# A change to a kernel

A Trainium2 kernel in raw Bass. Each change is traced through the code before it is run; then its result is given, and at the end why.

## The inputs

From the reference program:

~~~python
kernel_name = 'mk_hybrid_d2_jaxref_r4_1bf1d2'
~~~

The reference program's inputs, by name, type and shape:

~~~text
L0_attn_a_x: float32 [8, 512, 256]
L0_attn_a_Wq: float32 [256, 256]
L0_attn_a_Wk: float32 [256, 256]
L0_attn_a_Wv: float32 [256, 256]
L0_attn_a_Wproj: float32 [256, 256]
L0_attn_a_lq1: float32 [16]
L0_attn_a_lk1: float32 [16]
L0_attn_a_lq2: float32 [16]
L0_attn_a_lk2: float32 [16]
L0_attn_b_gamma_h: float32 [256]
L0_attn_b_wq_h: float32 [256, 512]
L0_attn_b_wkv_h: float32 [256, 1024]
L0_attn_b_wo_h: float32 [512, 256]
L0_attn_b_ln_g: float32 [256]
L0_attn_b_ln_b: float32 [256]
L0_attn_b_wqkv_l: float32 [256, 1536]
L0_attn_b_wo_l: float32 [512, 256]
L0_attn_b_rt_q: float32 [256]
L0_attn_b_rt_kv: float32 [256]
L0_ffn_router_w: float32 [256, 8]
L0_ffn_router_b: float32 [8]
L0_ffn_sw1: float32 [256, 512]
L0_ffn_sb1: float32 [512]
L0_ffn_sw2: float32 [512, 256]
L0_ffn_sb2: float32 [256]
L0_ffn_rw1: float32 [8, 256, 512]
L0_ffn_rb1: float32 [8, 512]
L0_ffn_rw2: float32 [8, 512, 256]
L0_ffn_rb2: float32 [8, 256]
L1_attn_a_W_in: float32 [1024, 256]
L1_attn_a_conv_w: float32 [512, 1, 4]
L1_attn_a_conv_b: float32 [512]
L1_attn_a_W_x: float32 [32, 512]
L1_attn_a_W_dt: float32 [16, 512]
L1_attn_a_b_dt: float32 [16]
L1_attn_a_A_log: float32 [16]
L1_attn_a_D: float32 [512]
L1_attn_a_W_out: float32 [256, 512]
L1_attn_b_Wq: float32 [256, 256]
L1_attn_b_bq: float32 [256]
L1_attn_b_Wk: float32 [256, 256]
L1_attn_b_bk: float32 [256]
L1_attn_b_Wv: float32 [256, 256]
L1_attn_b_bv: float32 [256]
L1_attn_b_Wo: float32 [256, 256]
L1_attn_b_bo: float32 [256]
L1_ffn_w_gate: float32 [704, 256]
L1_ffn_w_up: float32 [704, 256]
L1_ffn_w_down: float32 [256, 704]
~~~

## The kernel

This version passes the check below. Parts that the changes do not touch are left out, as marked.

~~~python
import math
from contextlib import ExitStack
import numpy as np
import concourse.bass as bass
from concourse import mybir
F32 = mybir.dt.float32
F32R = mybir.dt.float32r
BF16 = mybir.dt.bfloat16
U32 = mybir.dt.uint32
ALU = mybir.AluOpType
ACT = mybir.ActivationFunctionType
AX = mybir.AxisListType
P = 128
B, T, C = 8, 512, 256
# ... lines 15 to 18 left out
def bcast(ap, axis, n):
    a = ap.unsqueeze(axis)
    shape = list(a.shape)
    shape[axis] = n
# ... lines 23 to 35 left out
class Core:
    def __init__(self, nc, ctx):
        self.nc = nc
        self.res = ctx.enter_context(nc.sbuf_tensor("residual", [P, B, NT, C], F32))
        self.mv = ctx.enter_context(nc.sbuf_tensor("mean_var", [P, B, NT, 2], F32))
        self.rstd = ctx.enter_context(nc.sbuf_tensor("rstd", [P, B, NT], F32))
        self.std = ctx.enter_context(nc.sbuf_tensor("std", [P, B, NT], F32))
# ... lines 43 to 45 left out
        self.xn = ctx.enter_context(nc.sbuf_tensor("x_normed", [P, NT, C], F32))
        self.xnT = ctx.enter_context(nc.sbuf_tensor("x_normed_T", [P, KC, T], F32))
# ... lines 48 to 79 left out
DA_D = C // DA_H // 2
# ... lines 81 to 89 left out
def diff_attention(core, w, a, spill, beside, s_x, load_rows, load_tables):
    nc, ps = core.nc, core.ps
    NH = 2 * DA_H
    NS = B * NH
# ... lines 94 to 116 left out
    odd, vector_jobs, scalar_jobs, pool_jobs = (spread(x) for x in (table, vector_table, scalar_table, pool_table))
    place = {}
    for at in sorted(odd):
# ... lines 120 to 124 left out
    with own, ctx:
        def sb(name, shape, dt=F32):
            return ctx.enter_context(nc.sbuf_tensor("da_" + name, shape, dt))
        def sem(name):
            return own.named("da_" + name)
# ... lines 130 to 142 left out
        rr, t1, t2 = sb("rr", [P, 2, NT, 2]), sb("t1", [P, NT, 32]), sb("t2", [P, NT, 32])
# ... lines 144 to 148 left out
        s_mv, s_std, s_lam, s_ready, s_w, s_whi = (sem(x) for x in ("mv", "std", "lam", "ready", "w", "whi"))
        s_xn, s_raw, s_xhi, s_xlo, s_qkv, s_v, s_sq, s_sum, s_rms, s_qn, s_swap, s_rope, s_thi, s_hl = (
            sem(x) for x in ("xn", "raw", "xhi", "xlo", "qkv", "v", "sq", "sum", "rms", "qn", "swap", "rope", "thi", "hl"))
        s_s, s_e, s_tri, s_av, s_osb, s_att, s_var, s_std2, s_ln, s_outT = (
            sem(x) for x in ("s", "e", "tri", "av", "osb", "att", "var", "std2", "ln", "outT"))
        s_spill = [sem(f"spill{i}") for i in range(CHUNKS)]
        s_stack = [sem(f"stack{i}") for i in range(CHUNKS)]
        s_odd = sem("odd_filled")
        s_free = [sem(f"odd_free{i}") for i in range(NODD)]
# ... lines 158 to 161 left out
        def filled(eng, job):
            eng.wait_ge(s_odd, place[job] + 1)
        with nc.Block() as block:
            @block.sync
            def _(sp):
# ... lines 167 to 169 left out
                for b in range(B):
                    for i in range(CHUNKS):
                        n = CHUNKS * b + i
                        sp.wait_ge(s_hl, n + 1)
                        if b:
                            sp.wait_ge(s_stack[i], 32 * b)
                        for par in range(2):
                            for slot, src in enumerate((hi, lo, hi) if i % 2 == 0 else (hi, hi, lo)):
                                rows = spill[i, par, DA_D * slot:DA_D * slot + DA_D]
                                sp.dma_start(rows.rearrange("d (p t) -> (d p) t", t=T),
                                             src[64 * par:64 * par + 64, n % 2, :].bitcast(F32)).then_inc(s_spill[i], 16)
# ... lines 181 to 185 left out
            def _(pe):
# ... lines 187 to 217 left out
                def fill(job):
# ... lines 219 to 223 left out
                    if kind == "x":
                        pe.wait_ge(s_xn, b + 1)
# ... lines 226 to 274 left out
            def _(act):
# ... lines 276 to 290 left out
                def empty(job):
                    kind, b, i = job
                    bank, free = bank_of(job), free_of(job)
                    if kind in ("back", "out"):
                        return
                    filled(act, job)
                    if kind == "x":
                        if b:
                            act.wait_ge(s_xlo, b)
                        if b >= 4:
                            filled(act, ("out", b - 4, 1))
                        nc.scalar.copy(raw[:, i, :], bank).then_inc(s_raw, 1)
                        act.drain().then_inc(free, 1)
                    if kind == "qk":
                        if b == 0 and i == 0:
                            act.wait_ge(s_ready, 1)
                        if b and i == 0:
                            filled(act, ("turn", b - 1, CHUNKS - 1))
                        nc.scalar.copy(qk[:, i, :], bank).then_inc(s_qkv, 1)
                        act.drain().then_inc(free, 1)
                    if kind == "v":
                        if b >= 2 and i == 0:
                            act.wait_ge(s_av, DA_H * (b - 1))
                        nc.scalar.copy(vx[b % 2][:, 2 * i:2 * i + 2, :, 0:32],
                                       bank.rearrange("p (t h d) -> p t h d", t=2, d=32)).then_inc(s_v, 1)
                        act.drain().then_inc(free, 1)
                    if kind == "turn":
                        n = CHUNKS * b + i
                        if n >= 2:
                            act.wait_ge(s_spill[(n - 2) % CHUNKS], 96 * ((n - 2) // CHUNKS + 1))
                        nc.scalar.copy(hi[:, n % 2, :], bank).then_inc(s_thi, 1)
                    if kind == "heads":
                        act.wait_ge(s_xlo, min(b + 4, B))
                        nc.scalar.copy(outT[:, i, :], bank).then_inc(s_outT, 1)
                        act.drain().then_inc(free, 1)
                def root(kind, b):
                    if kind == "row":
                        act.wait_ge(s_mv, b + 1)
                        nc.scalar.activation(core.std[:, b, :], core.mv[:, b, :, 1], ACT.Sqrt, bias=core.eps[:, :],
                                             scale=1.0).then_inc(s_std, 1)
# ... lines 331 to 356 left out
            def _(dve):
                def groups(x):
                    return x.rearrange("p (c d r) -> p c d r", d=DA_D, r=4)
                def empty(job):
                    kind, b, i = job
                    bank, free = bank_of(job), free_of(job)
                    if kind == "turn":
                        n = CHUNKS * b + i
                        dve.wait_ge(s_thi, n + 1)
                        nc.vector.tensor_tensor(lo[:, n % 2, :], bank, hi[:, n % 2, :].bitcast(F32),
                                                ALU.subtract).then_inc(s_hl, 1)
                        dve.drain().then_inc(free, 1)
                    if kind == "back":
                        r = i % 2
                        filled(dve, job)
                        sums = bank.rearrange("p (t s d) -> p t s d", t=NT, s=2)
                        nc.vector.reciprocal(rr[:, r, :, :], sums[:, :, :, 32])
                        dve.drain()
                        nc.vector.tensor_tensor(t1[:, :, :], sums[:, :, 0, 0:32], bcast(rr[:, r, :, 0], 2, 32), ALU.mult)
                        nc.vector.tensor_tensor(t2[:, :, :], sums[:, :, 1, 0:32], bcast(rr[:, r, :, 1], 2, 32),
                                                ALU.mult).then_inc(free, 1)
                        dve.drain()
                        if i == 0 and b >= 2:
                            filled(dve, ("heads", b - 2, 1))
                        nc.vector.scalar_tensor_tensor(att[:, b % 2, :, i, :], t2[:, :, :], nlam[:, :], t1[:, :, :],
                                                       ALU.mult, ALU.add)
                    if kind == "out":
                        filled(dve, job)
                        nc.vector.tensor_tensor(core.res[:, b, 2 * i:2 * i + 2, :], bank.rearrange("p (t c) -> p t c", t=2),
                                                core.res[:, b, 2 * i:2 * i + 2, :], ALU.add).then_inc(free, 1)
                        if i == 1:
                            dve.drain()
                            token_stats(core, dve, b)
# ... lines 390 to 393 left out
                def normal(b, i):
                    dve.wait_ge(s_std, b + 1)
# ... lines 396 to 474 left out
            def _(pool):
# ... lines 476 to 502 left out
                def stack(b, i):
# ... lines 504 to 507 left out
                    dst = (qT, kT)[i % 2][g]
                    for par in range(2):
                        pool.dma_start(dst[64 * par:64 * par + DA_ROWS, :, :],
                                       spill[i, par]).then_inc(s_stack[i], 16)
# ... lines 512 to 517 left out
NE, TOPK = 8, 2
# ... lines 519 to 522 left out
UNIT = T
# ... lines 524 to 527 left out
class Choice:
    def __init__(self, core, w, space, tag):
        self.core, self.ys = core, w["moe_ys"]
        self.place = space.enter_context(core.nc.sbuf_tensor(f"{tag}_place", [P, B, NT, TOPK], U32))
# ... lines 532 to 542 left out
def experts(core, w, a, tag, choice, load_next=None, shared_first=B):
    nc, ps = core.nc, core.ps
    XT_BANK, UP_BANK, ROUTE_BANK, Y_BANK = 0, 2, 5, 6
# ... lines 546 to 565 left out
    with own, ctx:
        def sb(name, shape, dt=F32):
            return ctx.enter_context(nc.sbuf_tensor(f"{tag}_" + name, shape, dt))
        def sem(name):
            return own.named(f"{tag}_" + name)
# ... lines 571 to 578 left out
        chosen, before = sb("chosen", [P, NT, NE]), sb("before", [P, NT + 1, NE])
# ... lines 580 to 595 left out
        s_std, s_norm, s_xn, s_xT, s_xraw, s_xhi, s_xlo = (sem(n) for n in ("std", "norm", "xn", "xT", "xraw", "xhi", "xlo"))
        s_lg, s_lgs, s_exp, s_wt, s_rank, s_place = (sem(n) for n in ("lg", "lgs", "exp", "wt", "rank", "place"))
        s_w1, s_w1hi, s_w1lo, s_w2, s_w2hi, s_w2lo, s_b2 = (
            sem(n) for n in ("w1", "w1hi", "w1lo", "w2", "w2hi", "w2lo", "b2"))
        s_h, s_g, s_hs, s_y, s_ysb, s_total, s_table, s_sum = (
            sem(n) for n in ("h", "g", "hs", "y", "ysb", "total", "table", "sum"))
        s_scatter = [sem(f"scatter{k}") for k in range(2)]
        s_x = [sem(f"x{k}") for k in range(2)]
        s_stored = [sem(f"stored{k}") for k in range(2)]
# ... lines 605 to 621 left out
        with nc.Block() as block:
            @block.sync
            def _(sp):
# ... lines 625 to 645 left out
                def load_b2(l):
                    if l >= 2:
                        sp.wait_ge(s_sum, 2 * (number[loads[l - 2][2]] + 1))
                    sp.dma_start(b2[:, l % 2, :], a["moe_b2"][expert_of(l), :].partition_broadcast(P)).then_inc(s_b2, 16)
# ... lines 650 to 677 left out
            def _(pe):
                def turn_tokens(i):
# ... lines 680 to 682 left out
                    else:
                        pe.wait_ge(s_xn, normal_no[i] + 1)
# ... lines 685 to 702 left out
                def ranks(b):
                    pe.wait_ge(s_wt, b + 1)
                    pe.wait_ge(s_xraw, min(b + 2, B))
                    here = ps[:, XT_BANK, 0:NT * NE]
# ... lines 707 to 755 left out
            def _(act):
                def normalise_rows(i):
# ... lines 758 to 762 left out
                    last.then_inc(s_xn, 1)
# ... lines 764 to 808 left out
            def _(dve):
# ... lines 810 to 908 left out
                def take(i):
# ... lines 910 to 918 left out
                    for half in range(2):
                        dve.wait_ge(s_y, 2 * number[i] + half + 1)
# ... lines 921 to 987 left out
LB_FC = LB_I // P
# ... lines 989 to 991 left out
LB_NI = 6 * LB_FC
# ... lines 993 to 1002 left out
def routed_attention(core, w, a, choice, rounded):
    nc, ps = core.nc, core.ps
    NS = B * LB_NI
# ... lines 1006 to 1023 left out
    odd, vector_jobs, pool_jobs, scalar_jobs = spread(table), spread(spare), spread(fill_in), spread(roots)
# ... lines 1025 to 1027 left out
    for at in sorted(odd):
# ... lines 1029 to 1033 left out
    with own, ctx:
        def sb(name, shape, dt=F32):
            return ctx.enter_context(nc.sbuf_tensor("lb_" + name, shape, dt))
        def sem(name):
            return own.named("lb_" + name)
# ... lines 1039 to 1062 left out
        s_wl = [sem(f"wl{i}") for i in range(3)]
        s_fetch, s_added, s_stats, s_root, s_scales, s_ready, s_ml, s_whi, s_wlo, s_wh = (
            sem(n) for n in ("fetch", "added", "stats", "root", "scales", "ready", "ml", "whi", "wlo", "wh"))
        s_dots, s_row, s_prow, s_rank, s_hot, s_back, s_xl, s_raw, s_xhi, s_xlo, s_hnhi, s_hn = (
            sem(n) for n in ("dots", "row", "prow", "rank", "hot", "back", "xl", "raw", "xhi", "xlo", "hnhi", "hn"))
        s_gT, s_v, s_hv, s_qk, s_hqk, s_hhhi, s_hh = (
            sem(n) for n in ("gT", "v", "hv", "qk", "hqk", "hhhi", "hh"))
        s_s, s_mx, s_e, s_r, s_p, s_t, s_pt, s_av, s_loL, s_loH = (
            sem(n) for n in ("s", "mx", "e", "r", "p", "t", "pt", "av", "loL", "loH"))
        s_fin, s_fq, s_fout = sem("f4_in"), sem("f4_q"), sem("f4_out")
        s_odd = sem("odd_filled")
        s_free = [sem(f"odd_free{i}") for i in range(2)]
# ... lines 1075 to 1080 left out
        def filled(eng, job):
            eng.wait_ge(s_odd, place[job] + 1)
        with nc.Block() as block:
            @block.sync
            def _(sp):
# ... lines 1086 to 1089 left out
                for n, (src, dst, size) in enumerate(pieces):
# ... lines 1091 to 1094 left out
                    sp.dma_start(dst, fx[:, 0, 0:size]).then_inc(s_fout, 16)
                sp.wait_ge(s_fout, 16 * len(pieces))
            @block.tensor
            def _(pe):
                def scores(n):
                    b, m, kind, i, par = of(n)
# ... lines 1101 to 1132 left out
                def values(p):
                    b, m, kind, i, par = of(2 * p)
                    chunk, half = LB_FC * b + m, m // 2
                    pe.wait_ge(s_pt, 2 * p + 2)
                    if kind == "light" and i == 0:
                        pe.wait_ge(s_v, 6 * b + 3 * half + 3)
                        if chunk:
                            pe.wait_ge(s_loL, chunk)
                    if kind == "heavy":
                        pe.wait_ge(s_hv, 2 * b + half + 1)
# ... lines 1143 to 1251 left out
            def _(act):
# ... lines 1253 to 1264 left out
                def empty(job):
# ... lines 1266 to 1317 left out
                    if kind == "v":
                        half, t0 = i // 3, 2 * (i % 3)
                        tiles = min(2, LB_KT - t0)
                        if b and i % 3 == 0:
                            act.wait_ge(s_av, 3 * (LB_FC * (b - 1) + 2 * half + 1) + 2)
# ... lines 1323 to 1365 left out
            def _(dve):
# ... lines 1367 to 1385 left out
                def empty(job):
                    kind, b, i = job
                    bank = bank_of(job)
                    free = s_free[place[job] % 2]
                    if kind == "hh":
                        dve.wait_ge(s_hhhi, b + 1)
                        nc.vector.tensor_tensor(hh[1][:, :, :], bank.rearrange("p (t c) -> p t c", t=LB_ST),
                                                hh[0][:, :, :].bitcast(F32), ALU.subtract).then_inc(s_hh, 1)
                        dve.drain().then_inc(free, 1)
                    if kind == "y":
                        filled(dve, job)
                        nc.vector.tensor_tensor(core.res[:, b, 2 * i:2 * i + 2, :], bank.rearrange("p (t c) -> p t c", t=2),
                                                core.res[:, b, 2 * i:2 * i + 2, :], ALU.add).then_inc(free, 1)
                        if i == 1:
                            dve.drain()
                            token_stats(core, dve, b)
# ... lines 1402 to 1564 left out
MB_LV = 7
def state_space(core, w, choice):
    nc, ps = core.nc, core.ps
    SLOTS = 3 * NT
    NODD, PAIR_BANK, STATE_BANK, Y_BANK = 3, 3, 5, 6
# ... lines 1570 to 1584 left out
    odd, vector_jobs, scalar_jobs, pool_jobs = (spread(x) for x in (table, vector_table, scalar_table, pool_table))
# ... lines 1586 to 1590 left out
    with own, ctx:
        def sb(name, shape, dt=F32):
            return ctx.enter_context(nc.sbuf_tensor("mb_" + name, shape, dt))
        def sem(name):
            return own.named("mb_" + name)
# ... lines 1596 to 1607 left out
        s_A, s_odd, s_xn, s_xnT, s_xi, s_gz, s_cv, s_u, s_dbc, s_dt, s_bb, s_cc, s_ut, s_cd, s_bst, s_yT, s_res = (
            sem(x) for x in ("A", "odd_filled", "xn", "xnT", "xi", "gz", "cv", "u", "dbc", "dt", "bb", "cc", "ut", "cd",
                             "bst", "yT", "res"))
        s_ln, s_delta, s_dB, s_dA, s_cdp, s_bs, s_cf, s_cfv, s_cfa = (
            sem(x) for x in ("ln", "delta", "dB", "dA", "cdp", "bs", "cf", "cfv", "cfa"))
        s_fetch, s_added, s_stats, s_root, s_shift = (sem(x) for x in ("fetch", "added", "stats", "root", "shift"))
        s_p, s_mm, s_m, s_hp, s_h, s_yp, s_yr, s_y = (sem(x) for x in ("p", "mm", "m", "hp", "h", "yp", "yr", "y"))
# ... lines 1615 to 1618 left out
        def filled(eng, job):
            eng.wait_ge(s_odd, place[job] + 1)
        def emptied(eng, job):
            kind, b, i = job
            done, n = empty_by[kind]
            eng.wait_ge(done, n * b + i + 1)
        with nc.Block() as block:
            @block.tensor
            def _(pe):
# ... lines 1628 to 1660 left out
                def fill(job):
# ... lines 1662 to 1665 left out
                    if kind == "x":
                        pe.wait_ge(s_xn, b + 1)
# ... lines 1668 to 1670 left out
                    if kind == "xi":
                        pe.wait_ge(s_xnT, KC * (b + 1))
# ... lines 1673 to 1726 left out
            def _(act):
                def empty(job):
# ... lines 1729 to 1733 left out
                    if kind == "x":
                        nc.scalar.copy(core.xnT[:, i, :], bank).then_inc(s_xnT, 1)
# ... lines 1736 to 1796 left out
                def normal(b, i):
# ... lines 1798 to 1803 left out
                    last.then_inc(s_xn, 1)
# ... lines 1805 to 1814 left out
            def _(dve):
# ... lines 1816 to 1823 left out
                def scale(b, i):
# ... lines 1825 to 1827 left out
                    if b:
                        dve.wait_ge(s_xn, b)
# ... lines 1830 to 1879 left out
                def empty(job):
                    kind, b, i = job
                    bank = bank_of(job)
                    if kind == "cd":
                        filled(dve, job)
                        nc.vector.tensor_copy(cd[:, b % 2, :], bank[:, 0:NT]).then_inc(s_cd, 1)
                    if kind == "out":
                        filled(dve, job)
                        pair_of = slice(2 * i, 2 * i + 2)
                        nc.vector.tensor_tensor(core.res[:, b, pair_of, :], bank.rearrange("p (t c) -> p t c", t=2),
                                                core.res[:, b, pair_of, :], ALU.add).then_inc(s_res, 1)
                        if i == 1:
                            dve.drain()
                            token_stats(core, dve, b)
                            dve.drain()
                def tile_pairs(b, i):
                    n = NT * b + i
                    dve.wait_ge(s_p, n + 1)
                    here = ps[:, PAIR_BANK:PAIR_BANK + 2, :].rearrange("p a (l t) -> p (a l) t", t=P)[:, 0:MB_LV, :]
                    nc.vector.tensor_tensor(mm[:, :, :], here, w["mb_pairs"][:, :, :], ALU.mult).then_inc(s_mm, 1)
# ... lines 1900 to 1993 left out
def fp4_weights(core, w):
# ... lines 1995 to 1997 left out
    with own, ctx:
        def sem(name):
            return own.named("fw_" + name)
        s_tr, s_cp = sem("tr"), sem("cp")
        kinds = (("f4_wg", "f4_gT"), ("f4_wu", "f4_uT"), ("f4_wd", "f4_dT"))
        with nc.Block() as block:
            @block.tensor
            def _(pe):
                done = 0
                pe.wait_ge(core.loaded["f4"], core.loads["f4"])
                for k, (key, _) in enumerate(kinds):
                    rows = F4_IC if k < 2 else KC
# ... lines 2010 to 2047 left out
class FeedForward:
    def __init__(self, core, w, ctx, own, tag, tiles, turned_outside):
# ... lines 2050 to 2052 left out
        self.rstd = core.rstd[:, :, :].rearrange("p b t -> p (b t)").unsqueeze(2)
        self.both, self.xT, self.sc, self.inv, self.v, self.m, self.sg, self.hT, self.shift = tiles
        self.h, self.xn = self.both[:, :, 0:F4_I], self.both[:, :, F4_I:F4_W]
        self.outside = 2 if turned_outside else 0
        (self.s_q, self.s_xTp, self.s_xT, self.s_gu, self.s_sg, self.s_h, self.s_hTp, self.s_hT, self.s_y, self.s_res,
         self.s_std, self.s_shift, self.s_xn, self.s_rows, self.s_pad) = (
            own.named(f"{tag}_{n}") for n in ("q", "xTp", "xT", "gu", "sg", "h", "hTp", "hT", "y", "res", "std", "shift",
                                              "xn", "rows", "pad"))
    @staticmethod
    def tiles(core, ctx, tag):
        def sb(name, shape):
            return ctx.enter_context(core.nc.sbuf_tensor(tag + name, shape, F32))
# ... lines 2065 to 2081 left out
    def turn_x(self, pe, t, k):
# ... lines 2083 to 2086 left out
        for c in range(KC):
            last = nc.tensor.transpose(ps[:, 4, c * P:(c + 1) * P], self.xn[:, k, c * P:(c + 1) * P],
                                       self.core.ident[:, :])
        last.then_inc(self.s_xTp, 1)
    def gate_up(self, pe, t, k):
# ... lines 2092 to 2095 left out
        for key, c0, size, bank, at in (("f4_gT", 0, 512, 0, 0), ("f4_gT", 512, 192, 1, 0),
                                        ("f4_uT", 0, 320, 1, 192), ("f4_uT", 320, 384, 2, 0)):
            for c in range(KC):
                last = nc.tensor.matmul(ps[:, bank, at:at + size], self.xT[:, k, c, :], w[key][:, c, c0:c0 + size],
# ... lines 2100 to 2125 left out
    def roots(self, act, b0, b1):
        core = self.core
        self.nc.scalar.activation(core.std[:, b0:b1, :], core.mv[:, b0:b1, :, 1], ACT.Sqrt, bias=core.eps[:, :],
                                  scale=1.0).then_inc(self.s_std, 1)
    def normalised(self, act, t, k):
        if not self.known(t, 2 + self.outside):
            act.wait_ge(self.s_xTp, t - 1 - self.outside)
        self.nc.scalar.activation(self.xn[:, k, :], self.res[:, t, :], ACT.Identity, bias=self.shift[:, t, :],
                                  scale=self.rstd[:, t, :]).then_inc(self.s_xn, 1)
# ... lines 2135 to 2162 left out
    def scales(self, dve, b0, b1, part):
        core, nc = self.core, self.nc
        dve.wait_ge(self.s_std, part)
        nc.vector.reciprocal(core.rstd[:, b0:b1, :], core.std[:, b0:b1, :])
        dve.drain()
        t0, t1 = b0 * NT, b1 * NT
        nc.vector.scalar_tensor_tensor(self.shift[:, t0:t1, :], self.mv[:, t0:t1, 0:1], -1.0, self.rstd[:, t0:t1, :],
# ... lines 2170 to 2174 left out
    def rounded_x(self, dve, t):
        dve.drain()
        dve.wait_ge(self.s_xn, t + 1)
# ... lines 2178 to 2184 left out
    def statistics(self, dve, t):
# ... lines 2186 to 2191 left out
        nc.vector.tensor_copy(self.mv[:, t, :], core.mv1[:, 0, :]).then_inc(self.s_rows, 1)
    def dve_step(self, dve, t, k, statistics):
        dve.drain()
        if self.there(t, 2):
            dve.wait_ge(self.s_xn, t + 3)
# ... lines 2197 to 2203 left out
AB_H = 16
AB_D = C // AB_H
AB_ROWS = 48
AB_SPAN = AB_ROWS + 1
AB_RING = 3
# ... lines 2209 to 2211 left out
class Halves:
    def __init__(self, core, ctx, i):
        def sb(name, shape):
            return ctx.enter_context(core.nc.sbuf_tensor(f"ab_{name}{i}", shape, F32R))
        self.q = sb("qT", [P, 2, 4, T])
        self.k = sb("kT", [P, 4, T])
def full_attention(core, w, x, ctx, own, rings, scratch, late, first_ffn, last_ffn):
    nc, ps = core.nc, core.ps
    NP, NG, NI = AB_H // 2, AB_H // 4, AB_H * NT
    NS = B * NI
    LEAD = 37
    RING = 8
    NV = NS // 4
    MAX_BANK, EXP_BANK, SUM_BANK, ODD_BANK = 0, 3, 6, 7
    frame = {0: ("shift", 0, 1), 1: ("qk", 1, 2), 4: ("back", -1, 3), 10: ("heads", -1, 0),
             12: ("heads", -1, 1), 14: ("out", -1, 0), 16: ("shift", 0, 2), 17: ("out", -1, 1), 20: ("back", 0, 0),
             22: ("qk", 1, 3), 28: ("v", 1, 0), 30: ("v", 1, 1), 32: ("shift", 0, 3), 36: ("back", 0, 1),
             38: ("x", 2, 0), 40: ("x", 2, 1), 42: ("qk", 2, 0), 48: ("shift", 1, 0), 50: ("qk", 2, 1),
             52: ("back", 0, 2)}
    spins = {13: (1, 2), 36: (1, 3), 55: (2, 0), 61: (2, 1)}
    odd, place = {}, {}
    for f in range(-2, B + 1):
        for at, (kind, ahead, i) in sorted(frame.items()):
            b = f + ahead
            if 0 <= b < B:
                odd[f * NI + at] = (kind, b, i)
    odd[NS - 24], odd[NS - 20] = ("fx", 0, 0), ("fx", 0, 1)
    spin = {f * NI + at: (f + ahead, i) for f in range(-2, B) for at, (ahead, i) in spins.items() if 0 <= f + ahead < B}
# ... lines 2240 to 2245 stand in the diff
        def sb(name, shape, dt=F32):
            return ctx.enter_context(nc.sbuf_tensor("ab_" + name, shape, dt))
        def sem(name):
            return own.named("ab_" + name)
        qf, t1, qs, hi, lo, vx0 = scratch
        vx1, nmx, nmT, pt, osb, rr, att = late
# ... lines 2252 to 2259 stand in the diff
            sem(n) for n in ("m", "mx", "nmT", "s", "e", "av", "osb", "vx", "vset"))
        s_stack = [sem(f"stack{i}") for i in range(2)]
        s_shift = [sem(f"shift{i}") for i in range(2)]
        s_odd, s_free = sem("odd_filled"), sem("odd_free")
        spill_all, stack_all, shift_all = 16 * 6, 16 * 2, 16 * 2
        def of(n):
            b, r = divmod(n, NI)
            g, r = divmod(r, 16)
            j, i = divmod(r, 4)
            return b, g, j, 4 * g + i
        def half_of(n):
            b, g, j, h = of(n)
            return rings[(2 * b + g // 2) % AB_RING], h // 2 % 4, h % 2
        part.s_e, part.s_osb, part.s_rows, part.s_mx, part.s_std, part.s_rstd = s_e, s_osb, s_rows, s_mx, s_std, s_rstd
        def weights(eng):
            eng.wait_ge(core.loaded["ab"], core.loads["ab"])
        if True:
            def pe_slots(pe, lo, hi):
                def maxima(n):
                    b, g, qt, h = of(n)
                    half, p, par = half_of(n)
# ... lines 2281 to 2285 left out
                    nc.tensor.matmul(ps[:, MAX_BANK + n % 3, :], half.q[:, par, p, qt * P:(qt + 1) * P],
                                     half.k[:, p, :], start=True, stop=True).then_inc(s_m, 1)
                def scores(n):
                    b, g, j, h = of(n)
                    half, p, par = half_of(n)
# ... lines 2291 to 2294 left out
                    nc.tensor.matmul(ps[:, EXP_BANK + n % 3, :], half.k[:, p, j * P:(j + 1) * P],
                                     half.q[:, par, p, :], start=True, stop=True).then_inc(s_s, 1)
# ... lines 2297 to 2308 left out
                def fill(kind, b, i, half):
                    bank = ps[:, ODD_BANK, :]
                    u = place[kind, b, i]
                    if half == 0 and u:
                        pe.wait_ge(s_free, u)
                    if kind == "x":
                        pe.wait_ge(s_xn, b + 1)
                        for t in range(NT):
                            last = nc.tensor.transpose(bank[:, t * P:(t + 1) * P], core.xn[:, t, i * P:(i + 1) * P],
                                                       core.ident[:, :])
                    if kind == "qk":
                        if half == 0 and i == 0:
                            pe.wait_ge(s_xnT, 2 * b + 2)
                        ch = (i % 2) * 2 + i // 2
                        last = nc.tensor.matmul(bank, w["ab_wqk"][:, half, ch * P:(ch + 1) * P], core.xnT[:, half, :],
                                                start=(half == 0), stop=(half == 1))
                    if kind == "v":
                        for t in (2 * i, 2 * i + 1):
                            for c in range(KC):
                                last = nc.tensor.matmul(bank[:, (t % 2) * C:(t % 2 + 1) * C],
                                                        core.xnT[:, c, t * P:(t + 1) * P], w["ab_wv"][:, c, :],
                                                        start=(c == 0), stop=(c == KC - 1))
                    if kind == "fx":
                        pe.wait_ge(last_ffn.s_q, i + 1)
                        for c in range(KC):
                            last = nc.tensor.transpose(bank[:, c * P:(c + 1) * P], last_ffn.xn[:, i, c * P:(c + 1) * P],
# ... lines 2335 to 2338 left out
                    if kind == "back":
                        pe.wait_ge(s_osb, NG * b + i + 1)
# ... lines 2341 to 2343 left out
                    if kind == "heads":
                        pe.wait_ge(s_free, place["back", b, NG - 1] + 1)
# ... lines 2346 to 2348 left out
                    if kind == "out":
                        pe.wait_ge(s_free, place["heads", b, KC - 1] + 1)
                        t = 2 * i + half
                        part = bank[:, half * C:(half + 1) * C]
# ... lines 2353 to 2355 left out
                    if kind not in two_slots or half == 1:
# ... lines 2357 to 2359 left out
                for s in range(lo, hi):
                    if 0 <= s + 2 < NS:
                        scores(s + 2)
                    if 0 <= s + LEAD < NS:
# ... lines 2364 to 2366 left out
                    if s - 1 in odd and odd[s - 1][0] in two_slots:
                        fill(*odd[s - 1], 1)
                    if s in odd:
                        fill(*odd[s], 0)
                    if s == NS - 16:
                        pe.wait_ge(s_mx, NS)
                        last_ffn.gate_up(pe, 0, 0)
                    if s == NS - 5:
                        last_ffn.gate_up(pe, 1, 1)
            def act_roots(act, b0, b1):
                nc.scalar.activation(std[:, b0:b1, :], core.mv[:, b0:b1, :, 1], ACT.Sqrt, bias=core.eps[:, :],
                                     scale=1.0).then_inc(s_std, 1)
            def act_slots(act, lo, hi):
                def empty(kind, b, i):
                    bank = ps[:, ODD_BANK, :]
                    u = place[kind, b, i]
                    if kind == "x":
                        act.wait_ge(s_odd, u + 1)
                        last = nc.scalar.copy(core.xnT[:, i, :], bank)
                        last.then_inc(s_xnT, 1)
                        act.drain().then_inc(s_free, 1)
                    if kind == "qk":
                        act.wait_ge(s_odd, u + 1)
                        ch = (i % 2) * 2 + i // 2
                        if 4 * b + i >= 2:
                            act.wait_ge(s_hl, 4 * b + i - 1)
                        nc.scalar.activation(qf[:, i % 2, :], bank, ACT.Identity,
                                             bias=w["ab_bqk"][:, ch:ch + 1]).then_inc(s_qf, 1)
                        act.drain().then_inc(s_free, 1)
                    if kind == "v":
                        act.wait_ge(s_odd, u + 1)
                        nc.scalar.copy(vx[b % 2][:, 2 * i:2 * i + 2, :, 0:AB_D],
                                       bank.rearrange("p (t h d) -> p t h d", t=2, d=AB_D)).then_inc(s_vx, 1)
                        act.drain().then_inc(s_free, 1)
                    if kind == "fx":
                        act.wait_ge(s_odd, u + 1)
                        last_ffn.copy_x(act, i, i, ODD_BANK)
                        act.drain().then_inc(s_free, 1)
                    if kind == "shift":
                        act.wait_ge(s_odd, u + 1)
                        n = NG * b + i
                        if n >= 2:
                            act.wait_ge(s_shift[n % 2], shift_all * (n // 2))
                        nc.scalar.copy(nmT[:, i % 2, :], bank[0:16, 0:P]).then_inc(s_nmT, 1)
                        act.drain().then_inc(s_free, 1)
                    if kind == "heads":
                        act.wait_ge(s_odd, u + 1)
                        nc.scalar.activation(outT[:, i, :], bank, ACT.Identity,
                                             bias=w["ab_bv"][:, i:i + 1]).then_inc(s_free, 1)
                if lo == part.first_slot:
                    weights(act)
                for s in range(lo, hi):
                    if 0 <= s < NS:
                        act.wait_ge(s_s, s + 1)
                        if s >= RING:
# ... lines 2422 to 2436 stand in the diff
                    if s == NS - 31:
                        act.wait_ge(last_ffn.s_shift, 1)
                        last_ffn.normalised(act, 0, 0)
                        last_ffn.normalised(act, 1, 1)
                    if s == NS - 10:
                        last_ffn.normalised(act, 2, 0)
                    if s == NS - 12:
                        last_ffn.silu(act, 0, 0)
            def dve_scales(dve, b0, b1, count):
                dve.wait_ge(s_std, count)
                nc.vector.reciprocal(rstd[:, b0:b1, :], std[:, b0:b1, :])
                dve.drain().then_inc(s_rstd, 1)
            def dve_slots(dve, lo, hi):
                def empty(kind, b, i):
                    bank = ps[:, ODD_BANK, :]
                    u = place[kind, b, i]
                    if kind == "back":
                        dve.wait_ge(s_odd, u + 1)
                        sums = bank.rearrange("p (t h d) -> p t h d", t=NT, h=4)
                        if i == 0 and b:
                            dve.wait_ge(s_odd, place["heads", b - 1, KC - 1] + 1)
                        nc.vector.reciprocal(rr[:, :, :], sums[:, :, :, AB_D])
                        dve.drain()
                        nc.vector.tensor_tensor(att[:, :, 4 * i:4 * i + 4, :], sums[:, :, :, 0:AB_D],
                                                bcast(rr[:, :, :], 3, AB_D), ALU.mult).then_inc(s_free, 1)
                    if kind == "out":
                        dve.wait_ge(s_odd, u + 1)
                        dve.wait_ge(s_bo, b + 1)
                        nc.vector.tensor_tensor(core.res[:, b, 2 * i:2 * i + 2, :],
                                                bank.rearrange("p (t c) -> p t c", t=2),
                                                core.res[:, b, 2 * i:2 * i + 2, :], ALU.add).then_inc(s_free, 1)
                        if i == 1:
                            dve.drain()
                            token_stats(core, dve, b)
                            dve.drain().then_inc(s_rows, 1)
                def turn(b, i):
                    n = 4 * b + i
                    dve.wait_ge(s_turn[n % 2], 16 * 4 * (n // 2 + 1))
                    nc.vector.tensor_tensor(qs[:, i % 2, :], qs[:, i % 2, :], w["ab_sinT"][:, :],
                                            ALU.mult).then_inc(s_t2, 1)
                if lo == part.first_slot:
                    weights(dve)
                for s in range(lo, hi):
                    n = s + LEAD
                    if 0 <= n < NS:
                        b, g, qt, h = of(n)
                        dve.wait_ge(s_m, n + 1)
                        if n % 16 == 0 and n >= 32:
                            m = n // 16 - 2
                            dve.wait_ge(s_odd, place["shift", m // NG, m % NG] + 1)
                        col = 8 * (h % 2) + 4 * (h % 4 // 2) + qt
                        nc.vector.tensor_reduce(nmx[:, g % 2, col:col + 1], ps[:, MAX_BANK + n % 3, :], op=ALU.max,
                                                axis=AX.X, negate=True).then_inc(s_mx, 1)
                    if s in spin:
                        turn(*spin[s])
                    at = s if s in odd and odd[s][0] not in two_slots else s - 1
                    if at in odd and (at == s or odd[at][0] in two_slots):
                        empty(*odd[at])
                    if s == NS - 33:
                        last_ffn.scales(dve, 0, B - 1, 1)
                        last_ffn.pads(dve)
                    if s in (NS - 30, NS - 26):
                        last_ffn.rounded_x(dve, (s - NS + 30) // 4)
# ... lines 2500 to 2508 stand in the diff
                def normal(b):
                    pool.wait_ge(s_rstd, 1 if b < AB_EARLY else 2)
                    if b:
                        pool.wait_ge(s_odd, place["x", b - 1, KC - 1] + 1)
                    if b >= 3:
                        pool.wait_ge(s_odd, place["out", b - 3, 1] + 1)
                    for t in range(NT):
                        last = nc.gpsimd.tensor_scalar(core.xn[:, t, :], core.res[:, b, t, :], core.mv[:, b, t, 0:1],
                                                       rstd[:, b, t:t + 1], ALU.subtract, ALU.mult)
                    last.then_inc(s_xn, 1)
                    pool.drain()
                    nc.gpsimd.tensor_tensor(core.res[:, b, :, :], core.res[:, b, :, :], bcast(w["ab_bo"][:, :], 1, NT),
                                            ALU.add).then_inc(s_bo, 1)
                def rotate(b, i):
                    n = 4 * b + i
                    pool.wait_ge(s_qf, n + 1)
                    nc.gpsimd.tensor_tensor(t1[:, :], qf[:, i % 2, :], w["ab_cosT"][:, :], ALU.mult)
                    pool.drain()
                    pool.wait_ge(s_t2, n + 1)
                    nc.gpsimd.tensor_tensor(t1[:, :], t1[:, :], qs[:, i % 2, :], ALU.add)
                    pool.drain()
                    if n >= 2:
                        pool.wait_ge(s_spill[n % 2], spill_all * (n // 2))
                    nc.gpsimd.tensor_copy(hi[:, i % 2, :], t1[:, :])
                    pool.drain()
                    nc.gpsimd.tensor_tensor(lo[:, i % 2, :], t1[:, :], hi[:, i % 2, :].bitcast(F32),
                                            ALU.subtract).then_inc(s_hl, 1)
                    pool.drain()
                def stack(b, i):
                    n, here = 4 * b + i, 2 * b + i // 2
# ... lines 2539 to 2545 stand in the diff
                        rows = slice(64 * par, 64 * par + AB_SPAN)
                        dst = half.q[rows, par, :, :] if i % 2 == 0 else half.k[rows, :, :]
                        pool.dma_start(dst, x["ab_spill"][n % 2, par]).then_inc(s_stack[n % 2], 16)
                def shifts(n):
                    b, g = divmod(n, NG)
                    pool.wait_ge(s_nmT, n + 1)
                    for par in range(2):
                        row = 64 * par + AB_ROWS
                        pool.dma_start(rings[n // 2 % AB_RING].q[row:row + 1, par, 2 * (g % 2):2 * (g % 2) + 2, :],
                                       nmT[8 * par:8 * par + 8, g % 2, :]).then_inc(s_shift[n % 2], 16)
                for i in range(2):
# ... lines 2557 to 2564 stand in the diff
                for f in range(-2, B):
                    if f == 0:
                        pool.wait_ge(first_ffn.s_rows, F4_TILES)
                        value_columns(1)
                    if 0 <= f < B:
                        shifts(NG * f + 1)
                    if 0 <= f + 1 < B:
                        stack(f + 1, 0)
                        stack(f + 1, 1)
                        rotate(f + 1, 2)
                    if 0 <= f < B:
                        shifts(NG * f + 2)
                    if f + 2 < B:
                        normal(f + 2)
                    if 0 <= f + 1 < B:
                        stack(f + 1, 2)
                    if 0 <= f < B:
                        shifts(NG * f + 3)
                    if 0 <= f + 1 < B:
                        rotate(f + 1, 3)
                        stack(f + 1, 3)
                        shifts(NG * (f + 1))
# ... lines 2587 to 2589 left out
            def sp_program(sp):
                def turns(n):
                    sp.wait_ge(s_qf, n + 1)
                    if n >= 2:
                        sp.wait_ge(s_hl, n - 1)
                    for quarter in range(4):
                        sp.dma_start(qs[32 * (quarter ^ 1):32 * (quarter ^ 1) + 32, n % 2, :],
                                     qf[32 * quarter:32 * quarter + 32, n % 2, :]).then_inc(s_turn[n % 2], 16)
                def spill(n):
                    sp.wait_ge(s_hl, n + 1)
                    if n >= 2:
                        sp.wait_ge(s_stack[n % 2], stack_all * (n // 2))
                    for par in range(2):
                        for slot, src in enumerate((hi, lo, hi) if n % 2 == 0 else (hi, hi, lo)):
                            rows = x["ab_spill"][n % 2, par, AB_D * slot:AB_D * slot + AB_D]
                            sp.dma_start(rows.rearrange("d (p t) -> (d p) t", t=T),
                                         src[64 * par:64 * par + 64, n % 2, :].bitcast(F32)).then_inc(s_spill[n % 2], 16)
# ... lines 2607 to 2619 left out
def last_stages(core, w, x, store):
# ... lines 2621 to 2625 left out
    with own, ctx:
        def sb(name, shape, dt=F32):
            return ctx.enter_context(nc.sbuf_tensor("ab_" + name, shape, dt))
        rings = [Halves(core, ctx, 0)]
        with ExitStack() as space:
            last_tiles = FeedForward.tiles(core, space, "f40_")
        rings.append(Halves(core, ctx, 1))
        qf, t1 = sb("qf", [P, 2, T]), sb("t1", [P, T])
        rings.append(Halves(core, ctx, 2))
        scratch = (qf, t1, sb("qs", [P, 2, T]), sb("hi", [P, 2, T], F32R), sb("lo", [P, 2, T], F32R),
# ... lines 2636 to 2642 left out
        att = full_attention(core, w, x, ctx, own, rings, scratch, late, f1, f2)
        NS = att.NS
        end = {0: (NS + 3, NS + 8), 2: (NS + 8, NS + 11), 3: (NS + 11, NS + 13), 4: (NS + 13, NS + 16),
               6: (NS + 16, att.last_slot)}
        end_vector = {t + 1: slots for t, slots in end.items()}
        with nc.Block() as block:
# ... lines 2649 to 2655 left out
            def _(pe):
# ... lines 2657 to 2659 left out
                def beside_last(t):
                    if t in end:
                        att.pe(pe, *end[t])
                    if t == 8:
                        pe.wait_ge(att.s_rows, B)
# ... lines 2665 to 2669 left out
                att.pe(pe, -38, NS + 3)
                pe.wait_ge(att.s_e, NS)
                pe.wait_ge(att.s_osb, B * att.NG)
                pe.wait_ge(att.s_rows, B - 1)
                f2.every_tile(pe, lambda t, k: f2.pe_step(pe, t, k), 10, 4, beside_last)
            @block.scalar
            def _(act):
                def beside_first(t):
                    if t == 20:
                        act.wait_ge(f1.s_rows, AB_EARLY * NT)
# ... lines 2680 to 2682 left out
                def beside_last(t):
                    if t in end:
                        att.act(act, *end[t])
                    if t == 8:
                        act.wait_ge(att.s_rows, B)
# ... lines 2688 to 2700 left out
                act.wait_ge(f1.s_rows, F4_TILES)
                att.act_roots(act, AB_EARLY, B)
                att.act(act, -38, NS + 3)
# ... lines 2704 to 2706 left out
            def _(dve):
# ... lines 2708 to 2726 left out
                att.dve(dve, -38, NS + 3)
# ... lines 2728 to 2731 left out
def network(nc, a, out, stages=range(1, 9)):
    ctx = ExitStack()
    with ctx:
# ... lines 2735 to 2743 left out
        def group(name, space, items):
# ... lines 2745 to 2748 left out
            for key, src in items:
                w[key] = space.enter_context(nc.sbuf_tensor("w_" + key, list(src.shape), F32))
                dst = w[key][tuple([slice(None)] * len(src.shape))]
# ... lines 2752 to 2754 left out
        def issue(eng, what):
            name, moves = what
            for dst, src in moves:
                eng.dma_start(dst, src).then_inc(core.loaded[name], 16)
# ... lines 2759 to 2765 left out
        w["moe_xs"] = nc.dram_tensor("moe_xs", (ROWS, C), F32).ap()
        w["moe_ys"] = nc.dram_tensor("moe_ys", (ROWS, C), F32).ap()
        rounded = {key: nc.dram_tensor("rounded_" + key, tuple(a[key].shape), F32).ap() for key in ("f4_wg", "f4_wu", "f4_wd")}
        s_clear = ctx.enter_context(nc.semaphore("moe_cleared"))
# ... lines 2770 to 2798 left out
        def clear_regions(sp, part=0, parts=1):
            sp.wait_ge(s_zero, 1)
            blocks = ROWS // UNIT
            for k in range(part * 2 * blocks // parts, (part + 1) * 2 * blocks // parts):
                rows = (w["moe_xs"], w["moe_ys"])[k // blocks][k % blocks * UNIT:(k % blocks + 1) * UNIT, :]
                sp.dma_start(rows.rearrange("(p k r) c -> p k (r c)", p=P, r=2), bcast(zero[:, :], 1, 2)).then_inc(s_clear, 16)
# ... lines 2805 to 2812 left out
        with nc.Block() as block:
            @block.sync
            def _(sp):
                sp.wait_ge(s_clear, 16 * 2 * ROWS // UNIT)
# ... lines 2817 to 2838 left out
        for key, shape in (("f4_gT", [P, KC, F4_I]), ("f4_uT", [P, KC, F4_I]), ("f4_dT", [P, F4_IC, C])):
            w[key] = layer1.enter_context(nc.sbuf_tensor("w_" + key, shape, F32))
# ... lines 2841 to 2891 left out
def layout(x):
# ... lines 2893 to 2895 left out
    par, d, pair = np.meshgrid(np.arange(2), np.arange(AB_D), np.arange(4), indexing="ij")
# ... lines 2897 to 2986 left out
~~~

## The check

Each version is built for the chip and then run in the instruction-level simulator with its race detector on. The run must end, and the outputs must be finite and agree with the reference within bounds. A version can fail by a data race, a semaphore race, a deadlock, NaN or inf, wrong values, a read of memory that it has not written, or a refusal by the build. The simulator fills memory that was never written with NaN and refuses most reads of bytes that still belong to an earlier tile.

## Change 1, to the kernel above

~~~diff
--- before.py
+++ after.py
@@ -2240,6 +2240,9 @@
     for at in sorted(odd):
         place[odd[at]] = len(place)
     two_slots = ("qk", "out")
+    def emptied(at):
+        filled = at + (odd[at][0] in two_slots)
+        return filled + 2 if 0 <= at < NS - 4 else filled
     part = Attention()
     part.first_slot, part.last_slot, part.NS, part.NG = min(odd), max(max(odd) + 2, NS + 8), NS, NG
     if True:
@@ -2252,8 +2255,9 @@
         vx = [vx0, vx1]
         outT = core.xn[:, :, :].rearrange("p t c -> p (t c)").rearrange("p (c n) -> p c n", c=KC)
         std, rstd = sb("std", [P, B, NT]), sb("rstd", [P, B, NT])
-        s_std, s_rstd, s_rows, s_xn, s_xnT, s_qf, s_t2, s_hl, s_rows48, s_clear, s_bo = (
-            sem(n) for n in ("std", "rstd", "rows", "xn", "xnT", "qf", "t2", "hl", "rows48", "clear", "bo"))
+        s_std, s_rstd, s_rows, s_xn, s_xnT, s_qf, s_t2, s_hl, s_rows48, s_bo = (
+            sem(n) for n in ("std", "rstd", "rows", "xn", "xnT", "qf", "t2", "hl", "rows48", "bo"))
+        s_clear = [sem(f"clear{i}") for i in range(AB_RING)]
         s_turn = [sem(f"turn{i}") for i in range(2)]
         s_spill = [sem(f"spill{i}") for i in range(2)]
         s_m, s_mx, s_nmT, s_s, s_e, s_av, s_osb, s_vx, s_vset = (
@@ -2422,15 +2426,15 @@
                             act.wait_ge(s_av, (s - RING) // 4 + 1)
                         nc.scalar.activation(pt[:, s % RING, :], ps[:, EXP_BANK + s % 3, :], ACT.Exp,
                                              scale=AB_D ** -0.5).then_inc(s_e, 1)
-                    if s >= 18 and (s - 18) % 16 == 0 and (s - 18) // 16 < B * NG:
+                    if s >= 19 and (s - 19) % 16 == 0 and s < NS or s == NS + 2:
                         n = (s - 18) // 16
                         act.wait_ge(s_av, 4 * n + 4)
                         if n >= 2:
                             act.wait_ge(s_odd, place["back", (n - 2) // NG, (n - 2) % NG] + 1)
                         nc.scalar.copy(osb[:, n % 2, :], ps[:, SUM_BANK, :]).then_inc(s_osb, 1)
-                    at = s if s in odd and odd[s][0] not in two_slots else s - 1
-                    if at in odd and (at == s or odd[at][0] in two_slots):
-                        empty(*odd[at])
+                    for at in range(s - 3, s + 1):
+                        if at in odd and emptied(at) == s:
+                            empty(*odd[at])
                     if s == NS - 34:
                         act.wait_ge(s_rows, B - 1)
                         last_ffn.roots(act, 0, B - 1)
@@ -2500,9 +2504,14 @@
                     if s == NS - 11:
                         last_ffn.product(dve, 0, 0)
             def pool_program(pool):
-                def clear(half):
-                    nc.gpsimd.memset(half.q[:, :, :, :].bitcast(F32), 0.0)
-                    nc.gpsimd.memset(half.k[:, :, :].bitcast(F32), 0.0).then_inc(s_clear, 1)
+                def clear(i):
+                    for par in range(2):
+                        filled, blank = 64 * par, 64 * (1 - par)
+                        for dst in (rings[i].q[blank:blank + 64, par, :, :],
+                                    rings[i].q[filled + AB_SPAN:filled + 64, par, :, :],
+                                    rings[i].k[filled + AB_SPAN:filled + 64, :, :]):
+                            pool.dma_start(dst.rearrange("q p t -> q (p t)"),
+                                         x["ab_rows"][0, :].partition_broadcast(dst.shape[0])).then_inc(s_clear[i], 16)
                 def value_columns(i):
                     nc.gpsimd.memset(vx[i][:, :, :, 16:17], 1.0)
                     nc.gpsimd.memset(vx[i][:, :, :, 17:32], 0.0).then_inc(s_vset, 1)
@@ -2539,7 +2548,7 @@
                     half = rings[here % AB_RING]
                     pool.wait_ge(s_spill[n % 2], spill_all * (n // 2 + 1))
                     if here < AB_RING:
-                        pool.wait_ge(s_clear, here + 1)
+                        pool.wait_ge(s_clear[here], 16 * 6)
                     else:
                         pool.wait_ge(s_s, (here - AB_RING + 1) * NI // 2)
                     for par in range(2):
@@ -2557,8 +2566,8 @@
                     for par in range(2):
                         pool.dma_start(x["ab_spill"][i, par, AB_ROWS:AB_SPAN, :],
                                        x["ab_rows"][i:i + 1, :]).then_inc(s_rows48, 16)
-                for half in rings:
-                    clear(half)
+                for i in range(AB_RING):
+                    clear(i)
                 value_columns(0)
                 weights(pool)
                 pool.wait_ge(s_rows48, 16 * 4)
~~~

### Trace

1. The diff, hunk by hunk.
   - Hunk 1 adds `emptied(at)`: the ACT slot in which an odd job in ODD_BANK 7 is evacuated.
   - Hunk 2 replaces `s_clear` by a list of AB_RING = 3 semaphores.
   - Hunk 3 moves the ACT copy of SUM_BANK 6 to `osb` from slots 18+16n to 19+16n, with slot NS+2 for the last. It also dispatches ACT empties through `emptied`.
   - Hunk 4 replaces the GpSimd memsets of the rings by six DMAs per ring.
   - Hunk 5 makes `stack` wait for `s_clear[here]` at 96.
   - Hunk 6 calls `clear(i)` for each ring.

2. Osb count. NS = 8·64 = 512 and B·NG = 32.
   - s=19 gives n = 1//16 = 0, and s=35 gives n=1.
   - s=499 gives n = 481//16 = 30. The next candidate, 515, is not below 512.
   - s=514 gives n = 496//16 = 31.
   - `att.act(act, -38, NS+3)` reaches slot 514, so all 32 copies are issued once each, in order.

3. Does every ACT job still get emptied exactly once? One-slot jobs with 0 ≤ at < 508 empty at at+2, and `qk` at at+3. `range(s - 3, s + 1)` covers both distances. Negative jobs keep at, or at+1 for `qk`. The main call begins at -38; `qk` at -42 empties at -41 and `v` at -36 empties at -36, so nothing straddles that boundary. Tail heads at 522 and 524 empty at once inside the contiguous `end` ranges. `fx` at 488 and 492 empty at 490 and 494, before `gate_up(0)` at PE slot 496. The set is complete and its order is kept.

4. Can PE and ACT block each other, since ACT now empties later? The PE fill waits `s_free`, and PE slot p issues `scores(p+2)` before its fills. ACT slot a first needs scores(a), so PE blocked at slot p may rely on ACT slots up to p+2.
   - Shift at 0 empties at ACT 2, and PE slot 1 waits for it: 2 ≤ 3.
   - `qk` at 1 fills in slots 1 and 2 and empties at 4, where PE slot 4 waits.
   - Heads at 10 and 12 empty at 12 and 14, and PE slots 12 and 14 wait.
   - Shift at 16 empties at 18, and PE slot 17 waits: 18 ≤ 19.
   - `v` at 28 and 30 empties at 30 and 32; `x` at 38 and 40 empties at 40 and 42.
   - `qk` at 50 fills through 51 and empties at 53, and PE slot 52 waits: 53 ≤ 54.
   
   No case exceeds the bound.

5. Does the osb copy sit in front of an empty that PE needs? ACT 18 must free ODD_BANK for PE slot 17. With the copy at 18 it would first wait `s_av` for 4; at 19 the empty comes first. At slot 51 the copy precedes the `qk` empty at 53 and needs `s_av` 12, so values(11) must be issued by PE slot 52. PE slot 53 itself needs exp 52 through its score bank. That exp waits `s_av` for (52-8)//4+1 = 12, so values(11) is already issued by slot 52, in lines placed before the fills there. The exact values slot is left out, but this bound closes the question.

6. Consumers of osb. `back` (0,0) fills at PE 20 and waits `s_osb` 1 from ACT 19. (0,1) at 36 uses ACT 35, (0,2) at 52 uses 51, (0,3) at 68 uses 67, and (7,3) at 516 uses 514. Reuse of `osb[:, n % 2]` keeps its wait on `back` n-2. Would the next group's values overwrite SUM_BANK before the later copy? Exp 24 waits `s_av` 5, so the copy at 19 need not wait for those values; the PE-side wait stands in left-out lines and is not guessed.

7. Pool and DVE chains behind the later empties. `qk`(1,2) is emptied at 4 and its turn is at DVE 13. `qk`(1,3) is emptied at 25, turn at 36. `qk`(2,0) is emptied at 45, turn at 55. `qk`(2,1) is emptied at 53, turn at 61. `qk`(2,1), n=9, waits `s_hl` 8 from `rotate(1, 3)`. That rotation stands before `shifts(4)` in the pool program and needs only `nmT` 4 (ACT 34) and `s_t2` 8 (DVE 36). Shift n=4 at ACT 50 waits `shifts(2)`, which follows `rotate(1, 2)` and DVE 13. No cycle appears.

8. Buffer reuse after the delay. `xnT` is rewritten at 40 and 42. Its last old readers, `qk` at 22 and `v` at 28 and 30, precede the `x` fills on PE and release the bank. `outT` aliases `core.xn`; the heads empties still wait `s_odd`, and `normal` still waits `x` b-1 and `out` b-3. Both guards count PE fills that follow the ACT evacuation through `s_free`, so the delay leaves them valid.

9. Clear coverage. For par 0: q[64:128, 0], q[49:64, 0], k[49:64]. For par 1: q[0:64, 1], q[113:128, 1], k[113:128]. `stack` writes rows 0–48 and 64–112 of the matching half. The union is all of q and k, with no overlap between clear and stack. Later ring users rewrite the same stack rows, so zeros persist.

10. Shapes and legality. Each destination is [64 or 15, 4·512 = 2048]. The source row fills `ab_spill[i, par, 48:49, :]`, which feeds [49, 4, 512], so its length is 2048. The destination is F32R from an F32 source. The Trainium skill's DMA page says a float32r destination always casts and that a cast needs the GpSimd queue; these are `pool.dma_start`. The start partitions 49 and 113 are on a DMA, not an engine operand.

11. Is `ab_rows[0]` zero? Its definition is left out. Row 0 becomes row 48 of q, later replaced by the shift, and row 1 becomes row 48 of k, which must be one for the shift to add. `maxima` reads q before the shift, so the printed use fits zeros in row 0.

12. Semaphore order. Six DMAs of 16 give 96 per ring, and the wait is for exactly 96. The skill's DMA page says only the full count means the data landed; waiting for the total of all six meets that. The separate semaphore per ring keeps another ring's increments out. `here` = 0, 1, 2 wait on their own ring, and PE operands follow through `s_stack`.

13. Forecast: no fault follows from the printed lines. The riskiest new access is the DMA clear of unused ring rows ahead of the matmuls, closed by `pool.wait_ge(s_clear[here], 16 * 6)` before the stack DMAs. The remaining doubt is the left-out SUM_BANK guard and the content of `ab_rows[0]`. The version should pass.

Verdict before the run: it passes the check (chance of passing: 85 in 100).

### Result

The version passed the check. It also gave the right result on a Trainium2 chip.

## Why change 1 passed

A near version deadlocked:

~~~text
DeadlockException: Deadlock detected!
simulate(): machine quiescent with 11 timeline(s) still parked — deadlock:
  Core 0: PE waits for ACT, ACT waits for PE.
  The program has branches, so an instruction said to be still to come may never run.
  Core 0: PE is stuck at I-40517 (EventSemaphore, just before kernel.py:2108): ab_osb (Sem170) is 31 and must be >= 32. ACT I-43322 (TensorCopy, kernel.py:2434) would add 1, but comes 7 instructions after I-43311, where ACT is stuck.
[cut]
~~~

From that version to this one:

~~~diff
--- before.py
+++ after.py
@@ -2427,6 +2427,6 @@
                         nc.scalar.activation(pt[:, s % RING, :], ps[:, EXP_BANK + s % 3, :], ACT.Exp,
                                              scale=AB_D ** -0.5).then_inc(s_e, 1)
-                    if s >= 19 and (s - 19) % 16 == 0 and (s - 19) // 16 < B * NG:
-                        n = (s - 19) // 16
+                    if s >= 19 and (s - 19) % 16 == 0 and s < NS or s == NS + 2:
+                        n = (s - 18) // 16
                         act.wait_ge(s_av, 4 * n + 4)
                         if n >= 2:
~~~

The easiest place to break was the last copy of `SUM_BANK` into `osb`. Once the copy moves from slots 18+16n to 19+16n, n = 31 would fall at slot 19+496 = 515. ACT's main call is `att.act(act, -38, NS + 3)`, which ends at slot 514. Slot 515 belongs to `end[0]`, (515, 520), run beside the last feed-forward stage.

Apart from early work such as the `gate_up` calls at slots NS-16 and NS-5, PE does not enter that stage's `f2.every_tile` until `pe.wait_ge(att.s_osb, B * att.NG)` is met, which needs 32. The clause `or s == NS + 2` pulls the last copy back to slot 514. The index `(s - 18) // 16` gives 496//16 = 31 there, and still gives n at each 19+16n.

The near version kept 515. Its run reports `ab_osb` at 31 with 32 required, and ACT stuck 7 instructions before the copy that would add the last 1. The PE wait is likely the one just quoted, since the next instruction named is in the feed-forward code; the fill of `back` (7, 3) also needs 32. What ACT waits for from PE there is likely feed-forward work that PE issues after its wait; the message names only PE. The rule comes from the code and the message: a count that PE requires before a stage, where ACT raises it, must be raised by ACT work that does not depend on work that PE issues after its wait.

The trace in hindsight. The forecast was right. Step 2 decided it: it placed the last copy at 514 inside ACT's main call. It did not name the PE wait for 32 that makes this placement necessary, and step 13 ranked the DMA clear as the riskiest access instead.

Step 7 is false where it says `rotate(1, 3)` "needs only `nmT` 4 (ACT 34) and `s_t2` 8 (DVE 36)". It also waits `s_spill[1]` at 96·3 = 288, and `stack(1, 2)` before it waits `s_s` at 32. These do not close a cycle, as the passing run shows.

Steps 5, 6, 10 and 11 rested partly on left-out lines: the values slot, the `SUM_BANK` guard, the source dtype and the content of `ab_rows`. The check and the chip result show no fault from them in those runs.

To carry over. When a periodic copy is shifted by a slot, compute the slot of its last trip and check that it still falls inside the call that runs before another engine waits for the full count.
